# A change to a kernel

A Trainium2 kernel in raw Bass. Each change is traced through the code before it is run; then its result is given, and at the end why.

## The inputs

The reference program's inputs, by name, type and shape:

~~~text
x: float32 [50000, 96]
src: int32 [50000]
dst: int32 [50000]
edge_attr_32: float32 [50000, 32]
L0_gnn_W: float32 [96, 96]
L0_gnn_b: float32 [96]
L1_gnn_W1_msg: float32 [96, 96]
L1_gnn_W1_edge: float32 [32, 96]
L1_gnn_W1_root: float32 [96, 96]
L1_gnn_b1: float32 [96]
L1_gnn_W2_msg: float32 [96, 96]
L1_gnn_W2_edge: float32 [32, 96]
L1_gnn_W2_root: float32 [96, 96]
L1_gnn_b2: float32 [96]
L2_gnn_W: float32 [96, 96]
L2_gnn_b: float32 [96]
L3_gnn_W: float32 [96, 96]
L3_gnn_att_src: float32 [96]
L3_gnn_att_dst: float32 [96]
L3_gnn_bias: float32 [96]
~~~

## The kernel

This version passes the check below. Parts that the changes do not touch are left out, as marked.

~~~python
import numpy as np
import concourse.bass as bass
from concourse import mybir
from contextlib import ExitStack
F32 = mybir.dt.float32
I32 = mybir.dt.int32
F16 = mybir.dt.float16
ALU = mybir.AluOpType
ACT = mybir.ActivationFunctionType
D = 96
DE = 32
Q = 8
# ... lines 13 to 17 left out
NCH = K // Q
# ... lines 19 to 49 left out
def clear(sp, sems):
# ... lines 51 to 53 left out
    for first, last in zip(firsts, lasts):
        sp.sem_clear(range(first, last + 1))
# ... lines 56 to 86 left out
def segment_kernel(nc, x, src_k, dst_ext, dst_before, starts, edge_k, W0, b0, W1m, W1e, W1r, b1, W2m, W2e, W2r, b2,
                   Wg, bg, Wa, att, ba, out):
    ctx = ExitStack()
    with ctx:
        def sb(name, shape, dt=F32):
            return ctx.enter_context(nc.sbuf_tensor(name, shape, dt))
        def sem(name):
            return ctx.enter_context(nc.semaphore(name))
# ... lines 95 to 104 left out
        first, second, third, fourth, fifth = (ctx.enter_context(Stage(nc)) for _ in range(5))
        k.ident = sb("ident", [128, 128])
        k.before = sb("before", [128, 128])
# ... lines 108 to 123 left out
        k.through = sb("through", [D, 128])
# ... lines 125 to 129 left out
        numbering(nc, k, first, src_k, dst_ext)
        k.O = sb("O", [128, K + 1, D])
        entry(nc, k, first, x, dst_before, starts, xs, b0)
        layer0(nc, k, second, first, xs, h0, t1, r1, W0, W1m, W1r, b1)
        first.close()
# ... lines 135 to 142 left out
def numbering(nc, k, stage, src_k, dst_ext):
    EXACT = 3
    ctx = ExitStack()
    with ctx:
        def sb(name, shape, dt=F32):
            return ctx.enter_context(nc.sbuf_tensor("nu_" + name, shape, dt))
        def ps(name):
            return ctx.enter_context(nc.psum_tensor("nu_" + name, [128, 512], F32))
# ... lines 151 to 378 left out
def entry(nc, k, stage, x, dst_before, starts, xs, b0):
    RING = 8
    HOT = 4
    NHOT = K // HOT
# ... lines 383 to 385 left out
    with ctx:
        def sb(name, shape, dt=F32):
            return ctx.enter_context(nc.sbuf_tensor("en_" + name, shape, dt))
        def ps(name, banks=1):
            return ctx.enter_context(nc.psum_tensor("en_" + name, [128, banks * 512], F32))
# ... lines 391 to 402 left out
        after = sb("after", [128, 128])
# ... lines 404 to 605 left out
        def _(pe):
            for c in range(NHOT + 1):
                u, n = c % 2, HOT if c < NHOT else 1
                first, final = c == 0, c == NHOT
# ... lines 610 to 618 left out
                for q in range(n):
                    pe.matmul(psA[:, 0:K], hot_hi_p[:, u, q, :], hot_lo[:, u, q, :], start=first and q == 0, stop=final)
                for q in range(n):
                    done = pe.matmul(psB[:, 0:K], hot_hi_k[:, u, q, :], hot_lo[:, u, q, :],
                                     start=first and q == 0, stop=final)
                done.then_inc(tallied, 1)
def layer0(nc, k, stage, old, xs, hist, t1, r1, W0, Wm, Wr, b):
    SLOTS = 4
    HALF = Q // 2
    ctx = ExitStack()
    with ctx:
        def sb(name, shape, dt=F32):
            return ctx.enter_context(nc.sbuf_tensor("l0_" + name, shape, dt))
        def ps(name, banks):
            return ctx.enter_context(nc.psum_tensor("l0_" + name, [128, banks * 512], F32))
# ... lines 634 to 656 left out
        chained = sem("chained")
# ... lines 658 to 674 left out
        LAST = NCH + 2
        block = ctx.enter_context(nc.Block())
        @block.sync
        def _(sp):
# ... lines 679 to 683 left out
            for t in range(LAST + 1):
                if t < NCH:
                    sp.wait_ge(chained, t + 1)
# ... lines 687 to 696 left out
        def _(pool):
            for c in range(NCH):
                s = c % SLOTS
                if c >= SLOTS:
                    pool.wait_ge(turned_s, 2 * (c - SLOTS + 1))
                    pool.wait_ge(counted, c - SLOTS + 1)
                    pool.wait_ge(chained, c - SLOTS + 2)
# ... lines 704 to 714 left out
        def _(dve):
            dve.memset(w[D:D + 1, 0:D], 0.0)
            dve.memset(xT[D:D + 1, :, :], 1.0).then_inc(ready, 1)
            def chain(c):
                dve.wait_ge(gathered[c % SLOTS], 128 * (c // SLOTS + 1))
                S = tile(c)
                dve.tensor_copy(k.src[:, cols(c)], S[:, :, ROW])
                dve.drain()
                for q in range(Q):
                    at = c * Q + q
                    if at:
                        before = S[:, q - 1, 0:ROW] if q else tile(c - 1)[:, Q - 1, 0:ROW]
                        done = dve.scalar_tensor_tensor(S[:, q, 0:ROW], before, k.cont[:, at:at + 1],
                                                        S[:, q, 0:ROW], ALU.mult, ALU.add)
                        if q < Q - 1:
                            dve.drain()
                done.then_inc(chained, 1)
            def close():
                dve.wait_ge(carried, 1)
                dve.wait_ge(headed, 16)
                dve.tensor_tensor(F[:, 0, 0:ROW], F[:, 0, 0:ROW], sums, ALU.add).then_inc(chained, 1)
            def join(c):
# ... lines 737 to 751 left out
            def factors(c):
                u, n = c % 2, tiles(c)
                dve.wait_ge(rooted, c + 1)
                dve.reciprocal(rstd[:, u, 0:n], rstd[:, u, 0:n])
                dve.drain()
                norm_shift(dve, mv, rstd, shift, u, n, factored)
            for t in range(LAST + 1):
                if t < NCH:
                    chain(t)
                if 1 <= t < NCH + 2:
                    join(t - 1)
                    factors(t - 1)
# ... lines 764 to 766 left out
        def _(act):
            def count(c):
                act.wait_ge(chained, c + 1)
# ... lines 770 to 772 left out
            def root(c):
                u, n = c % 2, tiles(c)
                act.wait_ge(measured, c + 1)
                act.activation(rstd[:, u, 0:n], mv[:, u, 0:n, 1], ACT.Sqrt, bias=k.eps[:, :]).then_inc(rooted, 1)
            def apply(c):
                act.wait_ge(factored, c + 1)
                own = lambda q: k.O[:, c * Q + q, :]
                norm_apply(act, own, own, rstd, shift, c % 2, tiles(c)).then_inc(normed, 1)
            def copy(c, i, psum, to, turned, multiplied, copied):
                part = parts(c)[i]
                lanes = slice(part[0] * 128, (part[-1] + 1) * 128)
                act.wait_ge(turned, 2 * c + i + 1)
                if c >= 2:
                    act.wait_ge(multiplied, c - 1)
                act.activation(to[0:D, c % 2, lanes], psum[0:D, 0:len(part) * 128], ACT.Copy).then_inc(copied, 1)
            def take(c):
                u = c % 2
                act.wait_ge(multiplied, c + 1)
                if c >= 2:
                    act.wait_ge(stored[u], 32 * (c // 2))
                if c < NCH:
                    to = tr_out[:, u, :, :].rearrange("p (b q) d -> p b (q d)", b=4)
                    act.activation(to[:, 0:2, :], P[:, 0:2, 0:4 * D], ACT.Copy)
                    act.activation(to[:, 2:4, :], P[:, 2:4, 0:4 * D], ACT.Copy).then_inc(taken, 1)
                else:
                    act.activation(tr_out[:, u, 0, :], P[:, 0, 0:2 * D], ACT.Copy).then_inc(taken, 1)
            act.wait_ge(ready, 1)
            for t in range(LAST + 1):
                for i in range(2):
                    if t >= 2 and i < len(parts(t - 2)):
                        copy(t - 2, i, psX, xT, turned_x, multiplied, copied_x)
                    if t < NCH:
                        copy(t, i, psS, sT, turned_s, mixed, copied_s)
                if t < NCH:
                    count(t)
                if 1 <= t < NCH + 2:
                    root(t - 1)
                    apply(t - 1)
                if t >= 2:
                    take(t - 2)
                if t == NCH:
                    copy(NCH, 0, psS, sT, turned_s, mixed, copied_s)
                    count(NCH)
        @block.tensor
        def _(pe):
# ... lines 818 to 824 left out
            def turn_s(c, i):
                pe.wait_ge(chained, c + 1)
# ... lines 827 to 830 left out
            def mix(c):
                pe.wait_ge(copied_s, 2 * c + len(parts(c)))
                if c >= 1:
                    pe.wait_ge(joined, c)
                for q in range(tiles(c)):
                    last = pe.matmul(N[:, q, 0:D], sT[:, c % 2, q * 128:(q + 1) * 128], w0[:, :], start=True, stop=True)
                last.then_inc(mixed, 1)
            def multiply(c):
                pe.wait_ge(copied_x, 2 * c + len(parts(c)))
                if c >= 1:
                    pe.wait_ge(taken, c)
                for q in range(tiles(c)):
                    last = pe.matmul(P[:, q // 2, q % 2 * 2 * D:(q % 2 + 1) * 2 * D],
                                     xT[:, c % 2, q * 128:(q + 1) * 128], w[:, :], start=True, stop=True)
                last.then_inc(multiplied, 1)
            for t in range(LAST + 1):
# ... lines 847 to 855 left out
                if t == NCH:
                    pe.wait_ge(chained, NCH + 1)
                if t >= 2:
                    multiply(t - 2)
                if t == NCH:
                    turn_s(NCH, 0)
                if t < NCH + 1:
                    mix(t)
def layer1(nc, k, stage, old, name, table, root_rows, hist, edge_k, We, to, node):
    first = name == "a"
    SLOTS = 4
    HELD = 3
    ctx = ExitStack()
    with ctx:
        def sb(tag, shape, dt=F32):
            return ctx.enter_context(nc.sbuf_tensor(f"l1{name}_{tag}", shape, dt))
        def ps(tag, banks):
            return ctx.enter_context(nc.psum_tensor(f"l1{name}_{tag}", [128, banks * 512], F32))
# ... lines 874 to 882 left out
        if first:
# ... lines 884 to 897 left out
        WAYS = 1 if first else 2
# ... lines 899 to 906 left out
        headed = k.sem(f"l1{name}_headed")
        edged = sem("edged")
        if first:
            added = sem("added")
        chained = sem("chained")
        ends_turned = sem("ends_turned")
        ends_chained = sem("ends_chained")
        carried = sem("carried")
        joined = sem("joined")
        stored = [sem(f"stored{u}") for u in range(2)]
        if first:
            turned, copied, multiplied = sem("turned"), sem("copied"), sem("multiplied")
            taken_t, taken_r = sem("taken_t"), sem("taken_r")
        else:
# ... lines 921 to 927 stand in the diff
            clear(sp, old.sems)
            sp.dma_start(we[:, :], We).then_inc(weights, 16)
            if first:
                Wm, Wr, b = node
                sp.dma_start(w[0:D, 0:D], Wm).then_inc(weights, 16)
                sp.dma_start(w[0:D, D:2 * D], Wr).then_inc(weights, 16)
                sp.dma_start(w[D:D + 1, D:2 * D], b).then_inc(weights, 16)
            def load(c):
                if c < NCH:
                    for h in range(2):
                        if c >= 1:
                            sp.wait_ge(edged, 2 * (c - 1) + h + 1)
                        sp.dma_start(edge[:, h, :], edge_k[c][:, h * 512:(h + 1) * 512]).then_inc(edge_in[h], 16)
                if c >= HELD:
                    sp.wait_ge(turned if first else joined, c - HELD + 1)
                sp.dma_start(R[:, c % HELD, 0:tiles(c), :], rows(root_rows, c)).then_inc(rows_in[c % HELD], 16)
            def store(c):
                u, n = c % 2, tiles(c)
                if first:
                    sp.wait_ge(taken_t, c + 1)
                    sp.dma_start(rows(to[0], c), t_out[:, u, 0:n, :]).then_inc(stored[u], 16)
                    sp.wait_ge(taken_r, c + 1)
                    sp.dma_start(rows(to[1], c), r_out[:, u, 0:n, :]).then_inc(stored[u], 16)
                else:
                    sp.wait_ge(weighted, c + 1)
                    sp.dma_start(rows(to[0], c), t_out[:, u, 0:n, :]).then_inc(stored[u], 16)
            load(0)
            for t in range(LAST + 1):
                if t + 1 <= NCH:
                    load(t + 1)
# ... lines 958 to 965 stand in the diff
        def _(pool):
            for c in range(NCH):
                s = c % SLOTS
                if c >= SLOTS:
                    pool.wait_ge(joined, c - SLOTS + 1)
                    pool.wait_ge(kept[s], 16 * (c // SLOTS))
                for q in range(Q):
                    at = c * Q + q
                    pool.indirect_dma_start(G[:, s, q, :], None, table,
                                            bass.IndirectOffsetOnAxis(k.src[:, at:at + 1], 0))\
                        .then_inc(gathered[s], 16)
            for s in range(SLOTS):
                pool.wait_ge(kept[s], 16 * rounds(NCH, s, SLOTS))
            pool.indirect_dma_start(F[:, 0, :], None, hist, bass.IndirectOffsetOnAxis(k.hrow[:, 0:1], 0))\
                .then_inc(headed, 16)
        @block.vector
        def _(dve):
            if first:
                dve.memset(w[D:D + 1, 0:D], 0.0)
                dve.memset(xT[D:D + 1, :], 1.0)
            dve.memset(chain_out[:, 0:1], 0.0).then_inc(ready, 1)
            def chain(c):
                S = tile(c)
                V = S if first else E[c % WAYS][:, :, 0:D]
                if first:
                    dve.wait_ge(gathered[c % SLOTS], 128 * (c // SLOTS + 1))
                dve.wait_ge(edged, 2 * c + 2)
                if first:
# ... lines 994 to 1006 left out
                            dve.drain()
                done.then_inc(chained, 1)
            def close():
                dve.wait_ge(ends_turned, 1)
                dve.tensor_copy(chain_in[:, :], psE[0][0:D, 0:128])
                dve.drain()
                dve.tensor_tensor_scan(chain_out[:, 1:129], k.through[:, :], chain_in[:, :], 0.0, ALU.add, ALU.max)\
                   .then_inc(ends_chained, 1)
                dve.wait_ge(carried, 1)
                dve.wait_ge(headed, 16)
                dve.scalar_tensor_tensor(F[:, 0, :], psE[0][:, 512:512 + D], k.no_carry[:, 0:1], F[:, 0, :],
                                         ALU.add, ALU.max)
                dve.drain()
            def join(c):
                n, s = tiles(c), c % HELD
                r = R[:, s, 0:n, :]
                dve.wait_ge(rows_in[s], 16 * (c // HELD + 1))
                if c < NCH:
                    for q in range(n):
                        at = c * Q + q
                        last = dve.scalar_tensor_tensor(R[:, s, q, :], tile(c)[:, q, :], k.lastok[:, at:at + 1],
                                                        R[:, s, q, :], ALU.mult, ALU.add)
                else:
                    last = dve.tensor_tensor(r, F[:, :, :], r, ALU.add)
                dve.drain()
                if first:
                    dve.scalar_tensor_tensor(r, r, LEAK, r, ALU.mult, ALU.max).then_inc(joined, 1)
                else:
                    dve.scalar_tensor_tensor(r, r, LEAK, r, ALU.mult, ALU.max)
                    dve.drain()
                    dve.tensor_tensor(k.O[:, cols(c), :], k.O[:, cols(c), :], r, ALU.add).then_inc(joined, 1)
                    dve.drain()
                    norm_stats(dve, lambda q: k.O[:, c * Q + q, :], n, st, mv, c % 2, measured)
            def factors(c):
                dve.wait_ge(rooted, c + 1)
                norm_shift(dve, mv, rstd, shift, c % 2, tiles(c), factored)
            def weigh(c):
                u, n = c % 2, tiles(c)
                dve.wait_ge(exped, c + 1)
                dve.scalar_tensor_tensor(t_out[:, u, 0:n, D:2 * D], m[:, 0:n, :], MSG_EPS, t_out[:, u, 0:n, 0:D],
                                         ALU.add, ALU.mult).then_inc(weighted, 1)
# ... lines 1048 to 1061 stand in the diff
                act.preload_act_table_set("natural_log_exp_and_others")
            act.wait_ge(ready, 1)
            def copy(c):
                act.wait_ge(turned, c + 1)
                if c >= 1:
                    act.wait_ge(multiplied, c)
                act.activation(xT[0:D, 0:tiles(c) * 128], psT[0:D, 0:tiles(c) * 128], ACT.Copy).then_inc(copied, 1)
            def take(c):
                u, n = c % 2, tiles(c)
                act.wait_ge(multiplied, c + 1)
                if c >= 2:
                    act.wait_ge(stored[u], 32 * (c // 2))
                act.activation(t_out[:, u, 0:n, :], P[:, 0:n, 0:D], ACT.Copy).then_inc(taken_t, 1)
                act.activation(r_out[:, u, 0:n, :], P[:, 0:n, D:2 * D], ACT.Copy).then_inc(taken_r, 1)
            def root(c):
                u, n = c % 2, tiles(c)
                act.wait_ge(measured, c + 1)
                act.activation(lg[:, u, 0:n], mv[:, u, 0:n, 1], ACT.Ln, bias=k.eps[:, :])
                act.drain()
                act.activation(rstd[:, u, 0:n], lg[:, u, 0:n], ACT.Exp, scale=-0.5).then_inc(rooted, 1)
            def apply(c):
                u, n = c % 2, tiles(c)
                act.wait_ge(factored, c + 1)
                own = lambda q: k.O[:, c * Q + q, :]
                norm_apply(act, own, own, rstd, shift, u, n).then_inc(normed, 1)
                act.drain()
                if c >= 1:
                    act.wait_ge(weighted, c)
                act.activation(m[:, 0:n, :], k.O[:, cols(c), :], ACT.Relu).then_inc(relued, 1)
                act.drain()
                if c >= 2:
                    act.wait_ge(stored[u], 16 * (c // 2))
# ... lines 1094 to 1106 stand in the diff
            pe.wait_ge(ready, 1)
            def edges(c):
                u, s = c % WAYS, c % SLOTS
                if first:
                    if c >= 1:
                        pe.wait_ge(added, c)
                else:
                    if c >= WAYS:
                        pe.wait_ge(chained, c - WAYS + 1)
                    pe.wait_ge(gathered[s], 128 * (c // SLOTS + 1))
                for h in range(2):
                    half = slice(h * Q // 2, (h + 1) * Q // 2)
                    if not first:
                        pe.matmul(E[u][:, half, 0:D], k.ident[:, :], G[:, s, half, :], start=True, stop=False,
                                  skip_group_check=True)
                    pe.wait_ge(edge_in[h], 16 * (c + 1))
                    for i in range(Q // 2):
                        last = pe.matmul(E[u][:, h * Q // 2 + i, 0:D], edge[:, h, i * 128:(i + 1) * 128], we[:, :],
                                         start=first, stop=True, skip_group_check=not first)
                    last.then_inc(edged, 1)
            def close():
                pe.wait_ge(chained, NCH)
                pe.transpose(psE[0][0:D, 0:128], tile(NCH - 1)[:, Q - 1, :], k.ident[:, :]).then_inc(ends_turned, 1)
                pe.wait_ge(ends_chained, 1)
                pe.transpose(psE[0][:, 512:512 + D], chain_out[:, 0:128], k.ident[0:D, 0:D]).then_inc(carried, 1)
            def turn_rows(c):
                pe.wait_ge(joined, c + 1)
                if c >= 1:
                    pe.wait_ge(copied, c)
                turn(pe, psT, lambda q: R[:, c % HELD, q, :], tiles(c), k.ident).then_inc(turned, 1)
            def multiply(c):
                pe.wait_ge(copied, c + 1)
                if c >= 1:
                    pe.wait_ge(taken_r, c)
                for q in range(tiles(c)):
                    last = pe.matmul(P[:, q, 0:2 * D], xT[:, q * 128:(q + 1) * 128], w[:, :], start=True, stop=True)
# ... lines 1143 to 1156 stand in the diff
    ctx = ExitStack()
    with ctx:
        def sb(name, shape, dt=F32):
            return ctx.enter_context(nc.sbuf_tensor("l2_" + name, shape, dt))
        def ps(name, banks):
            return ctx.enter_context(nc.psum_tensor("l2_" + name, [128, banks * 512], F32))
        def sem(name):
            return stage.sem("l2_" + name)
        wg = sb("wg", [D + 1, D])
        w4 = sb("w4", [D + 1, D + 2])
        waT = sb("waT", [D, D])
        att_in = sb("att_in", [D, 2])
        G = sb("G", [128, SLOTS, Q, W2])
        F = sb("F", [128, 1, W2])
# ... lines 1171 to 1196 left out
        chained = sem("chained")
# ... lines 1198 to 1216 left out
        LAST = NCH + 3
        block = ctx.enter_context(nc.Block())
        @block.sync
        def _(sp):
# ... lines 1221 to 1227 left out
            for t in range(LAST + 1):
                if t < NCH:
                    sp.wait_ge(chained, t + 1)
# ... lines 1231 to 1255 left out
        def _(dve):
# ... lines 1257 to 1263 left out
            def chain(c):
                S = tile(c)
                dve.wait_ge(gathered[c % SLOTS], 128 * (c // SLOTS + 1))
                dve.drain()
                for q in range(Q):
                    at = c * Q + q
                    if at:
                        before = S[:, q - 1, :] if q else tile(c - 1)[:, Q - 1, :]
                        done = dve.scalar_tensor_tensor(S[:, q, :], before, k.cont[:, at:at + 1], S[:, q, :],
                                                        ALU.mult, ALU.add)
                        if q < Q - 1:
                            dve.drain()
                done.then_inc(chained, 1)
            def close():
# ... lines 1278 to 1281 left out
                dve.tensor_tensor(F[:, 0, :], F[:, 0, :], carry[:, :], ALU.add).then_inc(chained, 1)
            def join(c):
# ... lines 1284 to 1296 left out
            def measure(c):
                u, n = c % 2, tiles(c)
                dve.wait_ge(mixed, c + 1)
                dve.tensor_tensor(k.O[:, cols(c), :], k.O[:, cols(c), :], N[:, 0:n, 0:D], ALU.add).then_inc(added, 1)
                dve.drain()
                norm_stats(dve, lambda q: k.O[:, c * Q + q, :], n, st, mv, u, measured)
            def factors(c):
                dve.wait_ge(rooted, c + 1)
                norm_shift(dve, mv, rstd, shift, c % 2, tiles(c), factored)
# ... lines 1306 to 1308 left out
            for t in range(LAST + 1):
                if t >= 3:
                    factors(t - 3)
                if t < NCH:
                    chain(t)
                if 1 <= t < NCH + 2:
                    join(t - 1)
                if 2 <= t < NCH + 3:
                    measure(t - 2)
# ... lines 1318 to 1323 left out
        def _(act):
            def invert(c):
                u, n = c % 2, tiles(c)
                v = inv[:, u, 0:n, :]
                act.wait_ge(chained, c + 1)
# ... lines 1329 to 1338 left out
            def root(c):
                u, n = c % 2, tiles(c)
                act.wait_ge(measured, c + 1)
                act.activation(lg[:, u, 0:n], mv[:, u, 0:n, 1], ACT.Ln, bias=k.eps[:, :])
                act.drain()
                act.activation(rstd[:, u, 0:n], lg[:, u, 0:n], ACT.Exp, scale=-0.5).then_inc(rooted, 1)
            def apply(c):
                act.wait_ge(factored, c + 1)
                own = lambda q: k.O[:, c * Q + q, :]
                norm_apply(act, own, own, rstd, shift, c % 2, tiles(c)).then_inc(normed, 1)
# ... lines 1349 to 1353 left out
            def take(c):
                u, n = c % 2, tiles(c)
                act.wait_ge(multiplied, c + 1)
                if c >= 2:
                    act.wait_ge(stored[u], 16 * (c // 2))
                    act.wait_ge(taken_own, c - 1)
                for a, z, P in parts(n):
                    last = act.activation(t_out[:, u, a:z, :], P[:, 0:z - a, :], ACT.Copy)
                last.then_inc(taken, 1)
            act.preload_act_table_set("natural_log_exp_and_others")
            act.wait_ge(ready, 2)
            for t in range(LAST + 1):
                if t >= 3:
                    apply(t - 3)
# ... lines 1368 to 1373 left out
                if 2 <= t < NCH + 3:
                    root(t - 2)
                if t >= 3:
                    take(t - 3)
# ... lines 1378 to 1380 left out
        def _(pe):
# ... lines 1382 to 1392 left out
            def mix(c):
                pe.wait_ge(copied_v, c + 1)
                if c >= 1:
                    pe.wait_ge(added, c)
                for q in range(tiles(c)):
                    last = pe.matmul(N[:, q, 0:D], vT[:, q * 128:(q + 1) * 128], wg[:, :], start=True, stop=True)
                last.then_inc(mixed, 1)
# ... lines 1400 to 1404 left out
            def multiply(c):
                pe.wait_ge(copied_x, c + 1)
                if c >= 1:
                    pe.wait_ge(taken, c)
                for a, z, P in parts(tiles(c)):
                    for q in range(a, z):
                        last = pe.matmul(P[:, q - a, :], xT[:, q * 128:(q + 1) * 128], w4[:, :],
                                         start=True, stop=True)
                last.then_inc(multiplied, 1)
            for t in range(LAST + 1):
# ... lines 1415 to 1418 left out
                if t >= 3:
                    multiply(t - 3)
                if 1 <= t < NCH + 2:
                    mix(t - 1)
                if t == NCH:
                    pe.wait_ge(chained, NCH)
# ... lines 1425 to 1428 left out
def layer3(nc, k, stage, t4, hist, out):
    SLOTS = 4
# ... lines 1431 to 1433 left out
    with ctx:
        def sb(name, shape, dt=F32):
            return ctx.enter_context(nc.sbuf_tensor("l3_" + name, shape, dt))
        def ps(name):
            return ctx.enter_context(nc.psum_tensor("l3_" + name, [128, 512], F32))
# ... lines 1439 to 1475 left out
        exped = sem("exped")
        chained = sem("chained")
        diagonal = sem("diagonal")
        spread_top = sem("spread_top")
        maxed = sem("maxed")
        weighted = sem("weighted")
        turned = sem("turned")
        copied = sem("copied")
        carried = sem("carried")
        weighed = sem("weighed")
        mixed = sem("mixed")
        joined = sem("joined")
        tanhed = sem("tanhed")
        measured = sem("measured")
        rooted = sem("rooted")
        factored = sem("factored")
# ... lines 1492 to 1498 stand in the diff
            for t in range(NCH + 2):
                if t < NCH + 1:
                    if t >= 2:
                        sp.wait_ge(mixed, t - 1)
                    sp.dma_start(H[:, t % 2, 0:tiles(t), :], rows(t4, t)).then_inc(rows_in[t % 2], 16)
                c = t - 1
                if 0 <= c < NCH:
                    sp.wait_ge(chained, c + 1)
                    sp.dma_start(rows(hist, c), tile(c)).then_inc(kept[c % SLOTS], 16)
        @block.gpsimd
        def _(pool):
            def gather(c):
                s = c % SLOTS
                if c >= SLOTS:
                    pool.wait_ge(joined, c - SLOTS + 1)
                    pool.wait_ge(kept[s], 16 * (c // SLOTS))
                for q in range(Q):
                    at = c * Q + q
                    pool.indirect_dma_start(G[:, s, q, :], None, t4,
                                            bass.IndirectOffsetOnAxis(k.src[:, at:at + 1], 0))\
                        .then_inc(gathered[s], 16)
            def head():
                for s in range(SLOTS):
                    pool.wait_ge(kept[s], 16 * rounds(NCH, s, SLOTS))
                pool.indirect_dma_start(F[:, 0, :], None, hist, bass.IndirectOffsetOnAxis(k.hrow[:, 0:1], 0))\
                    .then_inc(headed, 16)
            def scatter(c):
                u = c % 2
                pool.wait_ge(normed, c + 1)
                for q in range(tiles(c)):
                    at = c * Q + q
# ... lines 1530 to 1542 stand in the diff
        def _(dve):
            dve.memset(ones[:, :], 1.0)
            dve.memset(top[:, 0:1], 0.0)
            dve.tensor_tensor(fixed[:, :], k.own[:, FIX, 1:2], k.has_dead[:, :], ALU.mult).then_inc(fixed_ready, 1)
            dve.tensor_tensor(own_score[:, :], k.own[:, :, 0], k.own[:, :, 1], ALU.add)
            dve.tensor_tensor(to_score[:, :], k.own[:, 0:K, 1], k.lastok[:, :], ALU.mult)
            dve.tensor_scalar(not_last[:, :], k.lastok[:, :], -1.0, BIG, ALU.add, ALU.mult)
            dve.tensor_scalar(masked[:, :], k.carry_into[:, :], -1.0, BIG, ALU.add, ALU.mult)
            dve.drain()
            dve.scalar_tensor_tensor(own_score[:, :], own_score[:, :], LEAK_ATT, own_score[:, :], ALU.mult, ALU.max)
            dve.scalar_tensor_tensor(to_score[:, :], k.dead[:, :], fixed[:, 0:1], to_score[:, :], ALU.mult, ALU.add)
            dve.wait_ge(started, 1)
            dve.tensor_copy(start[:, :], psR[:, 0:1])
            dve.drain()
            dve.tensor_tensor_scan(to_score[:, ::-1], k.next_same[:, ::-1], to_score[:, ::-1], start[:, 0:1],
                                   ALU.mult, ALU.add)
            dve.drain()
            def score(c):
# ... lines 1561 to 1563 left out
                if c >= 2:
                    dve.wait_ge(exped, c - 1)
# ... lines 1566 to 1587 left out
            def chain(c):
                S, u = tile(c), c % 2
                dve.wait_ge(scaled, c + 1)
                for q in range(Q):
                    if c or q:
                        before = S[:, q - 1, 0:W3] if q else tile(c - 1)[:, Q - 1, 0:W3]
                        done = dve.scalar_tensor_tensor(S[:, q, 0:W3], before, ex[:, u, 0, q:q + 1], S[:, q, 0:W3],
                                                        ALU.mult, ALU.add)
                        dve.drain()
                done.then_inc(chained, 1)
            def close_score():
                dve.tensor_scalar(diag[:, :], k.ident[:, :], top[:, K:K + 1], None, ALU.mult).then_inc(diagonal, 1)
                dve.wait_ge(spread_top, 1)
                dve.tensor_tensor(X[:, :], psR[:, 128:256], masked[:, :], ALU.add)
                dve.drain()
                dve.tensor_reduce(fixed_top[:, 0:1], X[:, :], mybir.AxisListType.X, ALU.max)
                dve.wait_ge(headed, 16)
                dve.drain()
                dve.tensor_tensor(fixed_top[:, 1:2], fixed_top[:, 0:1], F[:, 0, TOP:TOP + 1], ALU.max)
                dve.drain()
                dve.tensor_scalar(fixed_top[:, 2:3], fixed_top[:, 1:2], -1.0, None, ALU.mult)
                dve.tensor_tensor(fixed_top[:, 3:4], F[:, 0, TOP:TOP + 1], fixed_top[:, 1:2], ALU.subtract)\
                   .then_inc(maxed, 1)
                dve.wait_ge(exped, NCH - 1)
                dve.tensor_copy(dd[:, NCH % 2, 2, 0:1], fixed_top[:, 1:2])
                dve.drain()
                compare(NCH)
            def close():
                dve.wait_ge(turned, 1)
                dve.tensor_copy(XT[:, :], psX[:, 0:128]).then_inc(copied, 1)
                dve.wait_ge(carried, 1)
                dve.scalar_tensor_tensor(F[:, 0, 0:W3], F[:, 0, 0:W3], diag[:, 0:1], psF[:, 0:W3],
                                         ALU.mult, ALU.add).then_inc(chained, 1)
                dve.drain()
            def weigh(c):
                u, n = c % 2, tiles(c)
                dve.wait_ge(exped, c + 1)
                dve.tensor_tensor(total[:, 0:n], tile(c)[:, :, SCORE], ex[:, u, 2, 0:n], ALU.mult)
                dve.drain()
                dve.tensor_tensor(total[:, 0:n], total[:, 0:n], ex[:, u, 3, 0:n], ALU.add)
                dve.drain()
                dve.reciprocal(total[:, 0:n], total[:, 0:n])
                dve.drain()
                dve.tensor_tensor(share[:, u, :, 0:n], ex[:, u, 2:4, 0:n],
                                  total[:, 0:n].unsqueeze(1).to_broadcast([128, 2, n]), ALU.mult)\
                   .then_inc(weighed, 1)
            def join(c):
                u, n = c % 2, tiles(c)
                dve.wait_ge(mixed, c + 1)
                for q in range(n):
                    last = dve.scalar_tensor_tensor(e_out[:, c % 3, q, :], tile(c)[:, q, 0:D], share[:, u, 0, q:q + 1],
                                                    e_out[:, c % 3, q, :], ALU.mult, ALU.add)
                last.then_inc(joined, 1)
            def measure(c):
                u, n = c % 2, tiles(c)
                dve.wait_ge(tanhed, c + 1)
                dve.tensor_tensor(e_out[:, c % 3, 0:n, :], e_out[:, c % 3, 0:n, :], k.O[:, cols(c), :], ALU.add)
                dve.drain()
                norm_stats(dve, lambda q: e_out[:, c % 3, q, :], n, st, mv, u, measured)
            def factors(c):
                u, n = c % 2, tiles(c)
                dve.wait_ge(rooted, c + 1)
                dve.reciprocal(rstd[:, u, 0:n], rstd[:, u, 0:n])
                dve.drain()
                norm_shift(dve, mv, rstd, shift, u, n, factored)
# ... lines 1653 to 1672 stand in the diff
                u = c % 2
                act.wait_ge(scored, c + 1)
                if c >= 2:
                    act.wait_ge(weighed, c - 1)
                act.activation(ex[:, u, :, :], dd[:, u, :, :], ACT.Exp).then_inc(exped, 1)
                act.drain()
                for q in range(Q):
                    last = act.activation(tile(c)[:, q, 0:W3], tile(c)[:, q, 0:W3], ACT.Copy,
                                          scale=ex[:, u, 1, q:q + 1])
                last.then_inc(scaled, 1)
            def close():
                u = NCH % 2
                act.wait_ge(maxed, 1)
                act.activation(X[:, :], X[:, :], ACT.Exp, bias=fixed_top[:, 2:3]).then_inc(weighted, 1)
# ... lines 1687 to 1689 left out
                act.activation(ex[:, u, 2:4, 0:1], dd[:, u, 2:4, 0:1], ACT.Exp).then_inc(exped, 1)
            def mix(c):
                u, n = c % 2, tiles(c)
                if c >= 3:
                    act.wait_ge(normed, c - 2)
                act.wait_ge(weighed, c + 1)
                act.wait_ge(rows_in[u], 16 * (c // 2 + 1))
                for q in range(n):
                    last = act.activation(e_out[:, c % 3, q, :], H[:, u, q, 0:D], ACT.Copy, scale=share[:, u, 1, q:q + 1])
                last.then_inc(mixed, 1)
            def tanh(c):
                u, n = c % 2, tiles(c)
                act.wait_ge(joined, c + 1)
                act.activation(e_out[:, c % 3, 0:n, :], e_out[:, c % 3, 0:n, :], ACT.Tanh).then_inc(tanhed, 1)
            def root(c):
                u, n = c % 2, tiles(c)
                act.wait_ge(measured, c + 1)
                act.activation(rstd[:, u, 0:n], mv[:, u, 0:n, 1], ACT.Sqrt, bias=k.eps[:, :]).then_inc(rooted, 1)
            def apply(c):
                u, n = c % 2, tiles(c)
                act.wait_ge(factored, c + 1)
# ... lines 1711 to 1728 stand in the diff
            pe.matmul(psR[:, 0:1], k.carry_into[:, :], fixed[:, :], start=True, stop=True).then_inc(started, 1)
            pe.wait_ge(diagonal, 1)
            pe.matmul(psR[:, 128:256], ones[:, :], diag[:, :], start=True, stop=True).then_inc(spread_top, 1)
            pe.wait_ge(weighted, 1)
            pe.transpose(psX[:, 0:128], X[:, :], k.ident[:, :]).then_inc(turned, 1)
            pe.wait_ge(copied, 1)
            pe.wait_ge(chained, NCH)
            pe.matmul(psF[:, 0:W3], XT[:, :], tile(NCH - 1)[:, Q - 1, 0:W3], start=True, stop=True)\
              .then_inc(carried, 1)
def kernel(**inputs):
    import concourse.bacc as bacc
    from concourse.bass_utils import run_bass_kernel_spmd
    nc = bacc.Bacc("TRN2", target_bir_lowering=False, num_devices=1)
    arrays = {}
# ... lines 1743 to 1768 left out
~~~

## The check

Each version is built for the chip and then run in the instruction-level simulator with its race detector on. The run must end, and the outputs must be finite and agree with the reference within bounds. A version can fail by a data race, a semaphore race, a deadlock, NaN or inf, wrong values, a read of memory that it has not written, or a refusal by the build. The simulator fills memory that was never written with NaN and refuses most reads of bytes that still belong to an earlier tile.

## Change 1, to the kernel above

~~~diff
--- before.py
+++ after.py
@@ -921,7 +921,7 @@
             measured, rooted, factored, normed = sem("measured"), sem("rooted"), sem("factored"), sem("normed")
             relued, exped, weighted = sem("relued"), sem("exped"), sem("weighted")
         tile = lambda c: G[:, c % SLOTS, :, :] if c < NCH else F[:, :, :]
-        LAST = NCH + 3
+        LAST = NCH + 1
         block = ctx.enter_context(nc.Block())
         @block.sync
         def _(sp):
@@ -958,8 +958,8 @@
                 if t < NCH:
                     sp.wait_ge(chained, t + 1)
                     sp.dma_start(rows(hist, t), tile(t)).then_inc(kept[t % SLOTS], 16)
-                if t >= 3:
-                    store(t - 3)
+                if t >= 1:
+                    store(t - 1)
             for u in range(2):
                 sp.wait_ge(stored[u], (32 if first else 16) * rounds(NCH + 1, u, 2))
         @block.gpsimd
@@ -1048,14 +1048,16 @@
             for t in range(LAST + 1):
                 if t < NCH:
                     chain(t)
-                if not first and 2 <= t < NCH + 3:
-                    factors(t - 2)
-                if not first and t >= 3:
-                    weigh(t - 3)
-                if 1 <= t < NCH + 2:
-                    join(t - 1)
+                if not first and t >= 1:
+                    factors(t - 1)
+                if not first and t >= NCH:
+                    weigh(t - 1)
                 if t == NCH:
                     close()
+                if t < NCH + 1:
+                    join(t)
+                if not first and 1 <= t < NCH:
+                    weigh(t - 1)
         @block.scalar
         def _(act):
             if not first:
@@ -1094,13 +1096,13 @@
                 act.activation(t_out[:, u, 0:n, 0:D], m[:, 0:n, :], ACT.Exp, bias=k.msg_eps[:, :]).then_inc(exped, 1)
             for t in range(LAST + 1):
                 if first:
-                    if t >= 3:
-                        take(t - 3)
-                    if 2 <= t < NCH + 3:
-                        copy(t - 2)
-                elif 2 <= t < NCH + 3:
-                    root(t - 2)
-                    apply(t - 2)
+                    if t >= 1:
+                        take(t - 1)
+                    if t < NCH + 1:
+                        copy(t)
+                elif t >= 1:
+                    root(t - 1)
+                    apply(t - 1)
         @block.tensor
         def _(pe):
             pe.wait_ge(weights, 64 if first else 16)
@@ -1143,14 +1145,14 @@
                 last.then_inc(multiplied, 1)
             edges(0)
             for t in range(LAST + 1):
+                if first and t >= 1:
+                    multiply(t - 1)
                 if t + 1 < NCH:
                     edges(t + 1)
                 if t == NCH:
                     close()
-                if first and 2 <= t < NCH + 3:
-                    multiply(t - 2)
-                if first and 1 <= t < NCH + 2:
-                    turn_rows(t - 1)
+                if first and t < NCH + 1:
+                    turn_rows(t)
 def layer2(nc, k, stage, old, table, hist, t4, Wg, bg, Wa, att, ba):
     SLOTS = 3
     W2 = 2 * D
@@ -1492,7 +1494,7 @@
         normed = sem("normed")
         scattered = [k.sem(f"l3_scattered{u}") for u in range(2)]
         tile = lambda c: G[:, c % SLOTS, :, :] if c < NCH else F[:, :, :]
-        LAST = NCH + 5
+        LAST = NCH + 1
         block = ctx.enter_context(nc.Block())
         @block.sync
         def _(sp):
@@ -1530,13 +1532,13 @@
                     pool.indirect_dma_start(out, bass.IndirectOffsetOnAxis(k.nidx[:, at:at + 1], 0),
                                             k.O[:, at, :], None, bounds_check=NP - 1,
                                             oob_is_err=False).then_inc(scattered[u], 16)
-            for t in range(LAST + 1):
+            for t in range(NCH + 3):
                 if t < NCH:
                     gather(t)
-                if t == NCH + 1:
+                if t >= 2:
+                    scatter(t - 2)
+                if t == NCH:
                     head()
-                if t >= 5:
-                    scatter(t - 5)
             for u in range(2):
                 pool.wait_ge(scattered[u], 16 * sum(tiles(c) for c in range(u, NCH + 1, 2)))
         @block.vector
@@ -1653,20 +1655,17 @@
             for t in range(LAST + 1):
                 if t < NCH:
                     score(t)
-                if 4 <= t < NCH + 5:
-                    factors(t - 4)
-                if 1 <= t < NCH + 1:
-                    chain(t - 1)
-                    weigh(t - 1)
+                if t >= 1:
+                    measure(t - 1)
+                    factors(t - 1)
+                if t < NCH:
+                    chain(t)
                 if t == NCH:
                     close_score()
-                if t == NCH + 1:
                     close()
-                    weigh(NCH)
-                if 3 <= t < NCH + 4:
-                    measure(t - 3)
-                if 2 <= t < NCH + 3:
-                    join(t - 2)
+                if t < NCH + 1:
+                    weigh(t)
+                    join(t)
         @block.scalar
         def _(act):
             def exps(c):
@@ -1711,18 +1710,16 @@
                 norm_apply(act, lambda q: e_out[:, c % 3, q, :], lambda q: k.O[:, c * Q + q, :], rstd, shift, u, n)\
                     .then_inc(normed, 1)
             for t in range(LAST + 1):
-                if 3 <= t < NCH + 4:
-                    tanh(t - 3)
-                if 2 <= t < NCH + 3:
-                    mix(t - 2)
                 if t < NCH:
                     exps(t)
+                if t >= 1:
+                    root(t - 1)
+                    apply(t - 1)
                 if t == NCH:
                     close()
-                if 4 <= t < NCH + 5:
-                    apply(t - 4)
-                if 3 <= t < NCH + 4:
-                    root(t - 3)
+                if t < NCH + 1:
+                    mix(t)
+                    tanh(t)
         @block.tensor
         def _(pe):
             pe.wait_ge(fixed_ready, 1)
~~~

### Trace

1. The hunks, in order.
- Layer 1, `LAST = NCH + 1`: trip counts of all its loops over `t`.
- Layer 1 sync: `store(t - 1)` replaces `store(t - 3)`; touches t_out, r_out, `stored`, `taken_t`, `taken_r`, `weighted`.
- Layer 1 vector: factors(t-1), weigh(t-1), close, join(t) in a new order; touches G, F, R, k.O, mv, rstd, m, t_out.
- Layer 1 scalar: take(t-1), copy(t), or root(t-1) and apply(t-1).
- Layer 1 tensor: multiply(t-1), edges(t+1), close, turn_rows(t); psT, P, psE.
- Layer 3, `LAST = NCH + 1`.
- Layer 3 gpsimd: own bound `NCH + 3`, scatter(t-2), head at NCH.
- Layer 3 vector: measure/factors(t-1), chain(t), close_score and close in one trip, weigh(t), join(t).
- Layer 3 scalar: exps(t), root/apply(t-1), close, mix(t), tanh(t).

2. Layer 1 coverage. With t from 0 to NCH+1, `store(t - 1)` covers 0..NCH, so the closing waits on `rounds(NCH + 1, u, 2)` are reachable. Vector joins 0..NCH; factors run 0..NCH; weigh runs 0..NCH-2 in the late branch, then NCH-1 and NCH in the early branch. Each chunk appears once.

3. Layer 1, first form: can the engines deadlock? Trip 0: PE issues edges(0), edges(1) (waiting `added` 1), then turn_rows(0), waiting `joined` 1. DVE runs chain(0), join(0). ACT copy(0) waits `turned` 1. Trip 1: PE multiply(0) waits `copied` 1; ACT take(0) waits `multiplied` 1, then copy(1). SP at t=1 does load(2), needing `edged` 3 and 4, from edges(1); then store(0), needing `taken_t` 1. Trip 4: load(5) waits `turned` 3, which turn_rows(2) gave at PE trip 2. take(c) waits `stored[u]` for chunk c-2, issued at SP trip c-1. No cycle.

4. Layer 1, first form, last trip. At t=NCH PE does multiply(NCH-1), close, turn_rows(NCH). DVE close waits `ends_turned`, `carried` and `headed`. `headed` needs every `kept`; the last history DMA leaves SP at t=NCH-1, behind store(NCH-2), which needs take(NCH-2) at ACT trip NCH-1. The transposes in close overwrite psE[0] only after `pe.wait_ge(chained, NCH)`. Closed.

5. Layer 1, second form. ACT apply(c) waits `weighted` c and, from c=2, `stored[u]`. DVE trip c+1 does factors(c); weigh(c-1) was issued in trip c, so `weighted` c arrives. At t=NCH weigh(NCH-1) precedes close and join(NCH), and needs `exped` NCH from apply(NCH-1), whose `stored` wait is met by store(NCH-3) at SP trip NCH-2. mv's parity slot: join(t) rewrites mv[t%2] after factors(t-2) waited on `rooted`, so ACT's read is over. Closed.

6. Layer 1, a read moved closer to its writer. Join(t) now reads `tile(c)[:, q, :]` of the chunk that chain(t) has just written. Formerly chain(t) wrote chunk t while join(t-1) read chunk t-1, with the drains of chain(t) or of an earlier join in between. Now, at t=0, the sequence is the last chained update of tile(0)[:, 7, :], `done.then_inc(chained, 1)`, then `dve.wait_ge(rows_in[s], ...)`, then eight updates, the eighth reading tile(0)[:, 7, :]. Is a drain between? Join has none before those reads. The visible `dve.drain()` at the end of chain is indented one level deeper than the body of an `if at:`, as in layer 0, where the guard is `if q < Q - 1:`; the lines holding its condition are left out.

7. Does anything else order step 6? No DVE wait on `chained` exists. `rows_in` comes from load(c), which waits on `edged` of chunk c-1 and a join three chunks back, not on chain(c). The Trainium skill's Vector engine page says a same-engine read after write needs a semaphore and that the built-in flush does not make it visible; it also says one intervening op removed the staleness as measured, so seven earlier join updates would likely give right values in time. A race detector that counts drains or waits would still report it. This is a strong suspicion, resting on the omitted guard.

8. Layer 3 pool and SP. scatter(t-2) waits `normed` t-1, from apply(t-2) at ACT trip t-1, which needs gathers only up to chunk t-1. head at t=NCH follows scatter(NCH-2); SP issues the last `kept` DMA at t=NCH after `chained` NCH. scatter reaches NCH at t=NCH+2, inside `range(NCH + 3)`. Closed.

9. Layer 3 steady trips. DVE trip t: score(t); measure(t-1) on `tanhed` t; factors(t-1) on `rooted` t; chain(t) on `scaled` t+1; weigh(t); join(t) on `mixed` t+1. ACT: exps(t), root(t-1), apply(t-1), mix(t) on `weighed` t+1, tanh(t) on `joined` t+1. Each wait is met by the other engine's previous phase. Chain drains after every update here, so weigh and join read settled bytes; join's `share` scalar is ordered through `weighed` and `mixed`. No cycle.

10. Layer 3 closing trip: does it stall? DVE: close_score to `maxed`, compare(NCH), close. ACT's close waits `maxed` and gives `weighted`; PE transposes X (`turned`), DVE copies (`copied`), PE multiplies (`carried`). All advance.

11. Who writes `diag[:, 0:1]` before DVE close uses it as a multiplier of F? The printed DVE write there is the diagonal `k.ident` times top, which is not the intended factor. close_score computes `fixed_top[:, 3:4]`, old top minus new top, and no printed line reads it. The formula F times exp of that difference plus psF needs an exponential, so ACT must produce it, in the three left-out lines after `.then_inc(weighted, 1)` in ACT's close.

12. Is that ACT write ordered before DVE's read? DVE close waits `turned` and `carried`. Both descend from `weighted`, attached to the X activation ahead of the left-out lines; completion of one instruction says nothing of a later one. The `exped` increment, after the left-out lines, is awaited only by weigh(NCH), after close.

13. What ordered it earlier? In the removed schedule, trip NCH+1 began with factors(NCH-3), waiting `rooted` NCH-2; ACT issued root(NCH-3) at t=NCH after close(). So that wait covered ACT's whole close before DVE's close. The change puts `close()` directly behind `close_score()`, and root(NCH-1) now precedes ACT's close. The cover is gone.

14. Weighing. No deadlock, missing chunk or slot overrun was found, and timing leaves the values probably right. Two accesses lose their ordering: the last chained column read by layer 1's join, dependent on an omitted guard, met first, and the `diag` column in layer 3, dependent on three omitted lines but strongly implied by the formula. Either would be reported as an unordered access. The forecast is a data race; a pass remains possible if the omitted lines hold a drain and the factor is written elsewhere.

Verdict before the run: it fails with a data race (chance of passing: 29 in 100).

### Result

The version failed with a data race.

~~~text
RaceCondition: Single-core race (core 0)
READ(l1a_G) without proper synchronization with prior op WRITE(l1a_G) which is DVE instruction #2995, but this READ is only synchronized with DVE instructions through #2994.
Prior Instruction I-16340 : DVE TensorScalarPtr out=[dt.float32@l1a_G_set+672:[[3072, 128], [1, 96]]] in=[dt.float32@l1a_G_set+576:[[3072, 128], [1, 96]], dt.float32@restart_set+7:[[392, 128], [1, 1]], dt.float32@l1a_G_set+672:[[3072, 128], [1, 96]]] op0=AluOpType.add reverse0=False op1=AluOpType.max reverse1=False apply_transpose=False is_tensor_scalar_addr=False is_scalar_tensor_tensor=True is_tensor_tensor_scan=False negate_second_output=False  update:S[l1a_chained]++1
Current Instruction I-16349 : DVE TensorScalarPtr out=[dt.float32@l1a_R_set+672:[[2304, 128], [1, 96]]] in=[dt.float32@l1a_G_set+672:[[3072, 128], [1, 96]], dt.float32@lastok_set+7:[[392, 128], [1, 1]], dt.float32@l1a_R_set+672:[[2304, 128], [1, 96]]] op0=AluOpType.mult reverse0=False op1=AluOpType.add reverse1=False apply_transpose=False is_tensor_scalar_addr=False is_scalar_tensor_tensor=True is_tensor_tensor_scan=False negate_second_output=False 
~~~

## Trying a fix

Steps 6 and 7 found this fault: I-16340 writes `l1a_G` at +672 (7 × 96, column 7 of chunk 0), and I-16349, `join(0)`'s eighth update, reads it; sync reaches only #2994, not #2995. The printed-order gap of steps 11 to 13, likely the same slip, needs `exped` in layer 3's `close`.

~~~diff
--- before.py
+++ after.py
@@ -1019,4 +1019,5 @@
                 dve.drain()
             def join(c):
+                dve.drain()
                 n, s = tiles(c), c % HELD
                 r = R[:, s, 0:n, :]
@@ -1619,4 +1620,5 @@
                 dve.tensor_copy(XT[:, :], psX[:, 0:128]).then_inc(copied, 1)
                 dve.wait_ge(carried, 1)
+                dve.wait_ge(exped, NCH + 1)
                 dve.scalar_tensor_tensor(F[:, 0, 0:W3], F[:, 0, 0:W3], diag[:, 0:1], psF[:, 0:W3],
                                          ALU.mult, ALU.add).then_inc(chained, 1)
~~~

The drain completes chain's last column before any read in `join`, in both forms of layer 1. The scalar engine's `exps` raise `exped` NCH times and its `close` once, so NCH + 1 is reachable; that increment needs `compare(NCH)`, issued in `close_score`, likely nothing later from the vector engine. It also follows the left-out lines that likely write `diag`. The remaining risk is an unordered access inside other left-out lines, such as `score` or the norm helpers; a pass is likelier. Chance of passing: 82 in 100.

The patched version failed with a data race.

~~~text
RaceCondition: Single-core race (core 0)
WRITE(l1a_G) without proper synchronization with prior op READ(l1a_G) which is DVE instruction #3006, but this WRITE is only synchronized with DVE instructions through #3004. The current op is SDMA packets on SWDGE queue 0 (qPoolDynamic) engines 0,1,2,3,4,5,6,7,8,9,10,11,12,13,14,15 (#825 on engine 0).
Prior Instruction I-16357 : DVE TensorScalarPtr out=[dt.float32@l1a_G_set+768:[[3072, 128], [1, 96]]] in=[dt.float32@l1a_G_set+672:[[3072, 128], [1, 96]], dt.float32@restart_set+8:[[392, 128], [1, 1]], dt.float32@l1a_G_set+768:[[3072, 128], [1, 96]]] op0=AluOpType.add reverse0=False op1=AluOpType.max reverse1=False apply_transpose=False is_tensor_scalar_addr=False is_scalar_tensor_tensor=True is_tensor_tensor_scan=False negate_second_output=False 
[cut]
~~~

### A second try, on top of the first

The first fault is gone; another that it hid now shows. The message, cut after I-16357, says a queued gather writes `l1a_G` while its sync with the vector engine ends at #3004. I-16357, #3006, is the first update of `chain(1)`: it reads column 7 of chunk 0 at +672 and writes column 8 at +768. `gather` work for chunk 4 reuses slot 0 after `joined` 1 and `kept[0]` 16. Change 1 replaced `join(t - 1)` by `join(t)`, so `joined` 1 now precedes `chain(1)` instead of following it. `kept[0]` covers the history DMA, not `chain(1)`. The Pool queue must therefore wait for `chained` 2, in general `c - SLOTS + 2`, exactly as layer 0 does. Layer 3's `gather` has the same slip, since its `join(c)` now precedes `chain(c + 1)`, which reads `tile(c)[:, Q - 1, 0:W3]`; it needs the same wait.

~~~diff
--- before.py
+++ after.py
@@ -969,4 +969,5 @@
                 if c >= SLOTS:
                     pool.wait_ge(joined, c - SLOTS + 1)
+                    pool.wait_ge(chained, c - SLOTS + 2)
                     pool.wait_ge(kept[s], 16 * (c // SLOTS))
                 for q in range(Q):
@@ -1515,4 +1516,5 @@
                 if c >= SLOTS:
                     pool.wait_ge(joined, c - SLOTS + 1)
+                    pool.wait_ge(chained, c - SLOTS + 2)
                     pool.wait_ge(kept[s], 16 * (c // SLOTS))
                 for q in range(Q):
~~~

`chained` at `c - SLOTS + 2` is raised after every update of the next chunk, so its read of the old column 7 has ended before the slot is refilled. With four slots the awaited chunk is c - 3, gathered earlier, so neither layer can deadlock by it. Both waits stay below the chunk count. What remains is a further ordering that the old, later `join` supplied, perhaps in left-out lines, or the layer 3 accesses not yet reached by a run. Chance of passing: 80 in 100.

The patched version passed the check.

The run confirms the drain and, for layer 1, the `chained` wait; the version was not run on a chip. The races are cured, and order the old trips gave comes back explicitly. At `join(NCH)` the drain is redundant after layer 1's `close`. Layer 3's two hunks were never tested alone; the `exped` one guesses at left-out lines. The second try is wrong to say that layer 3's `gather` needs the new wait. There the Pool queue issues `scatter(c - 3)` before `gather(c)`. That scatter waits for `normed` at `c - 2`, which comes from `apply(c - 3)`, behind `factors(c - 3)` and so behind the reads of `chain(c - 3)`. The wait in layer 3 is therefore redundant. Layer 1's Pool queue has no such scatter, and there the wait is needed.

## Why change 1 failed

The rule: program order on that engine does not make a write visible to a later read, as the message and the Trainium skill's Vector engine page show; for the race detector a wait or an explicit drain must. In the passing kernel a whole later `chain` with its drains normally separated the two.

The second rule, from the second run: a slot may be refilled only after its last reader, and a chained chunk's last column is read once more by the next chunk's chain. The old `join(c)` ran after `chain(c + 1)`, so `joined` covered that read as well.

On a chip: the page says same-engine order is unsafe, but also that one intervening Vector op removed the staleness it measured, and seven other join updates stand between. Harm is therefore not settled.

The trace in hindsight. Steps 6 and 7 decided it. Step 6 rested on the left-out guard before chain's last drain; the result settles that no drain covers the last update. Step 9 says "No cycle" of layer 3; the runs do not contradict it. Steps 11 to 13 rested on three left-out lines: no run reported the missing order between the scalar engine's factor and `diag[:, 0:1]`. The patched version waits for `exped` there, so it does not show whether that fault was real.

The trace did not raise the refill of a slot whose last column the next chain still reads. The second run showed it in layer 1's first form, so the "No slot overrun" sense of step 14 was wrong, and it is a third access beside the two that step 14 counts. The "Closed" of step 5 likely leaves it out too, for layer 1's second form, where `chain`'s reads stand in left-out lines; no run reported it there. The "Closed" of step 8 is not touched by it, since the `normed` wait of an earlier `scatter` orders layer 3's refill.

One detail of step 4 is false: at t=NCH-1 the sync engine issues the history DMA ahead of `store(NCH-2)`, so the last history DMA stands behind `store(NCH-3)`. This does not change what the step concludes about a deadlock.

To carry over. When a change moves a consumer into the same trip as its producer on the Vector engine, check for a drain or wait after the producer's last write, since the old one-trip gap may have supplied it. Check also whether the consumer's semaphore, now raised earlier, still covers every other reader of the slot that it frees.
